# A change to a kernel

A Trainium2 kernel in Tile. Each change is traced through the code before it is run; then its result is given, and at the end why.

## The kernel

This version passes the check below.

~~~python
from contextlib import ExitStack
import concourse.bass as bass
import concourse.tile as tile
from concourse import mybir
from concourse.masks import make_identity
from concourse._compat import with_exitstack
F32 = mybir.dt.float32
BF16 = mybir.dt.bfloat16
FP8 = mybir.dt.float8e3
I32 = mybir.dt.int32
U32 = mybir.dt.uint32
U16 = mybir.dt.uint16
U8 = mybir.dt.uint8
AF = mybir.ActivationFunctionType
ALU = mybir.AluOpType
AX = mybir.AxisListType
P = 128
N_TOK, TOK_D = 32, 300
N_MH, EMB = 20, 64
ROW = EMB + 1
D1, D2, D3 = 1024, 512, 256
TOK_GROUP = 2
TOK_LAG = 3
TOK_BUFS = 6
HOT_BUFS = 2
FETCH_FROM = 4
FETCH_STEPS = 16.5
FETCH_AHEAD = {1: 25.0, 2: 19.5}
COLUMN_AHEAD = 4
COLUMN_LAG = 1
LOADS = 32
ROW_BYTES = 4 * TOK_D
WAKE = 27
EARLY = 3
BLOCK = 256
LAYER_TILES = 3
TWOS, ONES = 12, 8
SLOTS = 2 * LAYER_TILES
FRONT_STEPS = 24
FRONT_PACE = 2.0
TILE_STEPS = 10.4
TILE_STEPS_SUMS = 8.5
TILE_STEPS_LAST = 9.0
STORE_LAG = 2
HALF = P // 2
UPPER = 256.0
COUNT = 64.0
N_SMALL = 3 * N_MH + 4
ONEHOT = 6
SPLIT = 7
PART = 3 * SPLIT
STEPS = -(-HALF // ONEHOT)
TABLE_PACE = 1.5
LAYER_TIME = 2.5
SMALL = ("e1", "o4", "e2", "e3", "o1", "o2", "o3")
WIDE_IN_FRONT = ("mh1", "mh3", "oh2", "oh4")
COLUMN = {f: k * ROW for k, f in enumerate(("e1", "e2", "e3", "o1", "o2", "o3", "o4"))}
TOK_AT = 7 * ROW
WIDE_AT = COLUMN["o4"]
G_COLS = TOK_AT + TOK_D
IDX_MH = N_TOK
IDX_COLS = N_TOK + N_SMALL
@with_exitstack
def kernel_body(
    ctx: ExitStack,
    tc: tile.TileContext,
    idx: bass.AP,
    word: bass.AP,
    mh1: bass.AP,
    mh2: bass.AP,
    mh3: bass.AP,
    oh1: bass.AP,
    oh2: bass.AP,
    oh3: bass.AP,
    oh4: bass.AP,
    w1: bass.AP,
    b1: bass.AP,
    w2: bass.AP,
    b2: bass.AP,
    w3: bass.AP,
    b3: bass.AP,
    wd: bass.AP,
    bd: bass.AP,
    out: bass.AP,
):
    nc = tc.nc
    B = out.shape[0]
    NSUB, N = BLOCK // P, LAYER_TILES * P
    M1, M2, M3 = D1 // P, D2 // P, D3 // P
    tables = {"e1": mh1, "o4": oh4, "e2": mh2, "e3": mh3, "o1": oh1, "o2": oh2, "o3": oh3}
    slices, n_h = {}, 0
    for f in SMALL:
        n = -(-tables[f].shape[0] // P)
        slices[f] = (n_h, n_h + n)
        n_h += n
    tokp = ctx.enter_context(tc.tile_pool(name="tok", bufs=TOK_BUFS))
    const = ctx.enter_context(tc.tile_pool(name="const", bufs=1))
    idxp = ctx.enter_context(tc.tile_pool(name="idx", bufs=4))
    keyp = ctx.enter_context(tc.tile_pool(name="keys", bufs=1))
    scp = ctx.enter_context(tc.tile_pool(name="sc", bufs=2))
    ohp = ctx.enter_context(tc.tile_pool(name="onehot", bufs=HOT_BUFS))
    cp = ctx.enter_context(tc.tile_pool(name="counts", bufs=2))
    fp = ctx.enter_context(tc.tile_pool(name="fetched", bufs=2))
    gp = ctx.enter_context(tc.tile_pool(name="g", bufs=3))
    wp = ctx.enter_context(tc.tile_pool(name="wide", bufs=2))
    xp = ctx.enter_context(tc.tile_pool(name="x", bufs=1))
    hp = ctx.enter_context(tc.tile_pool(name="h", bufs=1))
    ps_h = ctx.enter_context(tc.tile_pool(name="ps_h", bufs=2, space=bass.MemoryType.PSUM))
    ps_c = ctx.enter_context(tc.tile_pool(name="ps_c", bufs=2, space=bass.MemoryType.PSUM))
    ps_g = ctx.enter_context(tc.tile_pool(name="ps_g", bufs=1, space=bass.MemoryType.PSUM))
    ps_v = ctx.enter_context(tc.tile_pool(name="ps_v", bufs=1, space=bass.MemoryType.PSUM))
    chunk_rows = [
        [(0, 300, 428)],
        [(0, 428, 556)],
        [(0, 556, 684)],
        [(1, 684, 748), (1 + EMB, 0, TOK_D - 2 * P)],
        [(0, TOK_D - 2 * P, TOK_D - P)],
        [(0, TOK_D - P, TOK_D)],
    ]
    chunk_k = [max(at + b - a for at, a, b in rows) for rows in chunk_rows]
    chunk_at = [1, 1 + 2 * ROW, 1 + 4 * ROW, WIDE_AT, G_COLS - 2 * P, G_COLS - P]
    NK = len(chunk_rows)
    N_EARLY = 3
    ident = const.tile([P, P], F32, name="ident")
    make_identity(nc, ident)
    ident_bf = const.tile([P, P], BF16, name="ident_bf")
    nc.vector.tensor_copy(ident_bf, ident)
    scale = const.tile([P, NK], F32, name="scale")
    nc.vector.memset(scale, 1.0)
    nc.vector.memset(scale[:, 0:1], 1.0 / N_MH)
    nc.vector.memset(scale[0:EMB, 1:2], 1.0 / N_MH)
    nc.vector.memset(scale[:, 4:6], 1.0 / N_TOK)
    nc.vector.tensor_reduce(scale[:, 3:4], ident[:, 0 : 1 + EMB], AX.X, ALU.add)
    nc.vector.tensor_scalar(
        scale[:, 3:4], scale[:, 3:4], 1.0 - 1.0 / N_TOK, 1.0 / N_TOK, op0=ALU.mult, op1=ALU.add
    )
    own = ps_v.tile([P, 512], F32, name="own")
    tok_sum = own[:, 128 : 128 + TOK_D]
    iota_i = keyp.tile([P, n_h], I32, name="iota_i", tag="low")
    nc.gpsimd.iota(iota_i, pattern=[[1, n_h]], base=0, channel_multiplier=0)
    iota_s = keyp.tile([P, n_h], BF16, name="iota_s", tag="keys")
    nc.vector.tensor_copy(iota_s, iota_i)
    nc.vector.tensor_copy(own[:, 0 : n_h // 2], iota_s.bitcast(F32))
    iota = own[:, 0 : n_h // 2].bitcast(BF16)
    first = const.tile([P, 2, N_SMALL], I32, name="first")
    lookups = [("e1", N_MH), ("e2", N_MH), ("e3", N_MH), ("o1", 1), ("o2", 1), ("o3", 1), ("o4", 1)]
    at = 0
    for f, n in lookups:
        nc.vector.memset(first[:, :, at : at + n], slices[f][0])
        at += n
    terms = const.tile([P, n_h, 3 * ROW], BF16, name="terms")
    minus_count = const.tile([P, P], BF16, name="minus_count")
    nc.vector.tensor_single_scalar(minus_count, ident, -1.0 / COUNT, op=ALU.mult)
    zeros = const.tile([P, ROW], F32, name="zeros")
    nc.vector.memset(zeros, 0.0)
    def load_tables(part0, tag):
        raw = hp.tile([P, PART, ROW], F32, name="raw", tag=tag)
        for f in SMALL:
            table, (h0, h1) = tables[f], slices[f]
            full, rest = divmod(table.shape[0], P)
            a, b = max(h0, part0), min(h0 + full, part0 + PART)
            if a < b:
                nc.sync.dma_start(
                    out=raw[:, a - part0 : b - part0, :],
                    in_=table[(a - h0) * P : (b - h0) * P, :].rearrange("(h p) d -> p h d", p=P),
                )
            if rest and part0 <= h0 + full < part0 + PART:
                nc.sync.dma_start(out=raw[rest:P, h0 + full - part0, :], in_=zeros[rest:P, :])
                nc.sync.dma_start(out=raw[0:rest, h0 + full - part0, :], in_=table[full * P :, :])
        return raw
    def convert_tables():
        tags = ("even", "odd")
        parts = range(0, n_h, PART)
        raws = [load_tables(parts[k], tags[k]) for k in range(2)]
        yield
        pieces = []
        for k, part0 in enumerate(parts):
            for at in range(part0, min(part0 + PART, n_h), SPLIT):
                pieces.append((k, at, min(at + SPLIT, part0 + PART, n_h)))
        def term(p, c):
            _, a, b = pieces[p]
            return terms[:, a:b, c * ROW : (c + 1) * ROW]
        def rows(p):
            k, a, b = pieces[p]
            return raws[k][:, a - parts[k] : b - parts[k], :]
        def make(p, c):
            if c == 0:
                nc.scalar.activation(term(p, 0), rows(p), AF.Copy, scale=COUNT)
                return
            _, a, b = pieces[p]
            left = ps_h.tile([P, SPLIT, ROW], F32, name="left", tag="ph")[:, 0 : b - a, :]
            nc.tensor.matmul(left, ident, rows(p), start=True, stop=False)
            for k in range(c):
                nc.tensor.matmul(left, minus_count, term(p, k), start=False, stop=(k == c - 1))
            nc.scalar.activation(term(p, c), left, AF.Copy, scale=COUNT)
        for step in range(len(pieces) + 2):
            for c in (2, 1, 0):
                if 0 <= step - c < len(pieces):
                    make(step - c, c)
            k, _, b = pieces[min(max(step - 2, 0), len(pieces) - 1)]
            if step >= 2 and b in parts and k + 2 < len(parts):
                raws.append(load_tables(parts[k + 2], tags[k % 2]))
            yield 1
    w1_sb = const.tile([P, NK, D1], F32, name="w1_sb")
    w2_sb = const.tile([P, M1, D2], F32, name="w2_sb")
    w3_sb = const.tile([P, M2, D3], F32, name="w3_sb")
    wd_sb = const.tile([P, M3], F32, name="wd_sb")
    b1_sb = const.tile([P, M1], F32, name="b1_sb")
    b2_sb = const.tile([P, M2], F32, name="b2_sb")
    b3_sb = const.tile([P, M3], F32, name="b3_sb")
    bd_sb = const.tile([1, 1], F32, name="bd_sb")
    def load_weights():
        nc.vector.memset(w1_sb[0:1, 3, :], 0.0)
        for k, rows in enumerate(chunk_rows):
            for at, a, b in rows:
                nc.sync.dma_start(out=w1_sb[at : at + b - a, k, :], in_=w1[a:b, :])
        nc.sync.dma_start(out=w2_sb, in_=w2.rearrange("(k p) m -> p k m", p=P))
        nc.sync.dma_start(out=w3_sb, in_=w3.rearrange("(k p) m -> p k m", p=P))
        for sb, dram in ((wd_sb, wd), (b1_sb, b1), (b2_sb, b2), (b3_sb, b3), (bd_sb, bd)):
            nc.sync.dma_start(out=sb, in_=dram)
    g_of = {}
    def features(t):
        if t not in g_of:
            g_of[t] = gp.tile([P, G_COLS], F32, name="g")
        return g_of[t]
    n_groups = N_TOK // TOK_GROUP
    n_all = B // P * n_groups + TOK_LAG
    summed = set()
    token_indices = {}
    def add_up(t, q, rows):
        a, b = rows
        if q == 0:
            nc.vector.tensor_add(tok_sum, a, b)
        else:
            nc.vector.tensor_add(tok_sum, tok_sum, a)
            to = tok_sum
            if q == n_groups - 1:
                to = features(t)[:, TOK_AT:G_COLS]
                summed.add(t)
            nc.vector.tensor_add(to, tok_sum, b)
    def tokens():
        under_way = []
        for n in range(n_all):
            if n < n_all - TOK_LAG:
                t, q = divmod(n, n_groups)
                it = token_indices[t // NSUB][:, t % NSUB, :].bitcast(U32)
                tok_rows = tokp.tile([P, TOK_GROUP * TOK_D], F32, name="tok_rows")
                rows = []
                for r in range(TOK_GROUP):
                    j = q * TOK_GROUP + r
                    if j == N_TOK - 1 and t in fetched:
                        rows.append(fetched.pop(t))
                        continue
                    rows.append(tok_rows[:, r * TOK_D : (r + 1) * TOK_D])
                    nc.gpsimd.indirect_dma_start(
                        out=rows[-1],
                        out_offset=None,
                        in_=word,
                        in_offset=bass.IndirectOffsetOnAxis(ap=it[:, j : j + 1], axis=0),
                    )
                under_way.append((t, q, rows))
            if n >= TOK_LAG:
                add_up(*under_way.pop(0))
            yield 1
    fetched, columns = {}, {}
    word_bytes = word.bitcast(U8).rearrange("n d -> (n d)").unsqueeze(0)
    def load_column(t):
        columns[t] = fp.tile([1, P], I32, name="column")
        nc.sync.dma_start(
            out=columns[t], in_=idx[t * P : (t + 1) * P, N_TOK - 1 : N_TOK].rearrange("n o -> o n")
        )
    def column_offsets(t):
        column = columns[t]
        low = ROW_BYTES & -ROW_BYTES
        nc.vector.tensor_single_scalar(column, column, ROW_BYTES // low, op=ALU.mult)
        nc.vector.tensor_single_scalar(column, column, low.bit_length() - 1, op=ALU.logical_shift_left)
    def fetch(t):
        rows = fp.tile([P, TOK_D], F32, name="fetched").bitcast(U8)
        column = columns.pop(t)
        for p0 in range(0, P, LOADS):
            _, values = nc.values_load_multi_w_load_instructions(
                column[:, p0 : p0 + LOADS],
                engines=[mybir.EngineType.SP],
                min_val=0,
                max_val=(word.shape[0] - 1) * ROW_BYTES,
                skip_runtime_bounds_check_because="the indices are rows of the table",
            )
            for i, value in enumerate(values):
                p = p0 + i
                nc.sync.dma_start(out=rows[p : p + 1, :], in_=word_bytes[:, bass.ds(value, ROW_BYTES)])
                if p == P - 1:
                    fetched[t] = rows.bitcast(F32)
                yield 1
    def load_indices(blk):
        b0 = blk * BLOCK
        it = idxp.tile([P, NSUB, N_TOK], I32, name="it")
        nc.sync.dma_start(
            out=it, in_=idx[b0 : b0 + BLOCK, 0:N_TOK].rearrange("(s p) c -> p s c", p=P)
        )
        ix = keyp.tile([P, 2, N_SMALL], I32, name="ix")
        nc.sync.dma_start(
            out=ix, in_=idx[b0 : b0 + BLOCK, IDX_MH:IDX_COLS].rearrange("(p f) c -> p f c", f=2)
        )
        token_indices[blk] = it
        return ix
    def lookup_keys(ix):
        low = keyp.tile([P, 2, N_SMALL], I32, name="low", tag="low")
        nc.vector.tensor_single_scalar(low, ix, P - 1, op=ALU.bitwise_and)
        nc.vector.tensor_single_scalar(ix, ix, 7, op=ALU.logical_shift_right)
        keys = keyp.tile([P, 2, 2 * N_SMALL], BF16, name="keys", tag="keys")
        view = keys.rearrange("p w (f c) -> p w f c", f=2)
        nc.vector.tensor_copy(view[:, 0], low)
        nc.vector.tensor_add(view[:, 1], ix, first)
        return keys
    def key_columns(keys):
        two = ps_c.tile([P, 2, 512], F32, name="pc")
        pk = two[:, 0, 0:P].bitcast(BF16).rearrange("p (w c) -> p w c", w=2)
        for w in range(2):
            nc.tensor.transpose(pk[:, w, :], keys[:, w, :], ident_bf)
        sc = scp.tile([P, P, 2, 2], BF16, name="sc")
        def evict():
            nc.vector.tensor_copy(
                sc.rearrange("p c w d -> p w c d"), pk.unsqueeze(3).to_broadcast([P, 2, P, 2])
            )
        return sc, evict
    def one_hots(sc, s, i):
        b = i * ONEHOT
        rows = min(ONEHOT, HALF - b)
        hot = ohp.tile([P, 2 * ONEHOT, n_h], BF16, name="hot")
        shape = [P, 2 * rows, n_h // 2, 2]
        at = s * HALF + b
        nc.vector.tensor_tensor(
            hot[:, 0 : 2 * rows, :].rearrange("p i (n d) -> p i n d", d=2),
            iota.rearrange("p (n d) -> p n d", d=2).unsqueeze(1).to_broadcast(shape),
            sc[:, at : at + rows].rearrange("p b w d -> p (b w) d").unsqueeze(2).to_broadcast(shape),
            ALU.is_equal,
        )
        upper = hot.rearrange("p (k w) n -> p k w n", w=2)[HALF:P, 0:rows, 0, 0:P]
        nc.scalar.activation(upper, upper, AF.Copy, scale=UPPER)
        return hot
    def counts(cnt, hot, i):
        b = i * ONEHOT
        rows = min(ONEHOT, HALF - b)
        n = rows // 2
        pc = ps_c.tile([P, 2, 512], F32, name="pc")
        for k in range(rows):
            at = k % n * n_h
            nc.tensor.matmul(
                pc[:, k // n, at : at + n_h], hot[:, 2 * k, 0:P], hot[:, 2 * k + 1, :], start=True, stop=True
            )
        nc.scalar.activation(
            cnt[:, :, b : b + rows].rearrange("l h (g k) -> l h g k", g=2),
            pc[:, :, 0 : n * n_h].rearrange("l g (k h) -> l h g k", h=n_h),
            AF.Copy,
        )
    def field_columns(g, pair):
        a, b = COLUMN[pair[0]], COLUMN[pair[-1]]
        by_field = g[:, 0:TOK_AT].rearrange("p (f d) -> p f d", d=ROW)
        return by_field[:, a // ROW : b // ROW + 1 : max((b - a) // ROW, 1)]
    def small_sums(t, cnt):
        by_slice = cnt.bitcast(FP8)
        for i in (0, 2, 4, 6):
            pair = SMALL[i : i + 2]
            n = len(pair)
            pg = ps_g.tile([P, 2, 3 * ROW], F32, name="pg")
            def evict(pair=pair, n=n, pg=pg):
                nc.vector.tensor_reduce(
                    field_columns(features(t), pair),
                    pg[:, 0:n, :].rearrange("p f (c d) -> p f d c", c=3),
                    AX.X,
                    ALU.add,
                )
            for j, f in enumerate(pair):
                h0, h1 = slices[f]
                for h in range(h0, h1):
                    nc.tensor.matmul(
                        pg[:, j, :], by_slice[:, h, :], terms[:, h, :], start=(h == h0), stop=(h == h1 - 1)
                    )
                    yield evict if f == pair[-1] and h == h1 - 1 else None
    def wide_term(g):
        wide = wp.tile([P, 1], F32, name="wide")
        nc.vector.tensor_reduce(
            wide,
            g[:, 2 * ROW - 1 : 8 * ROW - 1].rearrange("p (c d) -> p c d", d=2 * ROW)[:, :, 0:2],
            AX.XY,
            ALU.add,
        )
        nc.vector.tensor_add(g[:, WIDE_AT : WIDE_AT + 1], wide, g[:, 0:1])
    x_ring = xp.tile([P, SLOTS, NK, P], F32, name="x")
    class Block:
        def __init__(self, first, n):
            self.first, self.n, self.missing = first, n * P, NK * n
            at = first % SLOTS
            self.x = x_ring[:, at : at + n]
        def transpose(self, t, ks):
            at = t - self.first
            g = features(t)
            n = 3
            banks = len(ks) // n
            if banks > 1:
                two = ps_c.tile([P, 2, 512], F32, name="pc")
            else:
                two = ps_h.tile([P, 1, n * P], F32, name="pt", tag="ph")
            pt = two[:, :, 0 : n * P].rearrange("p a (c b) -> p a c b", c=n)
            for j, k in enumerate(ks):
                c = chunk_at[k]
                nc.tensor.transpose(pt[:, j // n, j % n, :], g[:, c : c + P], ident)
            self.missing -= len(ks)
            def evict():
                nc.vector.tensor_tensor(
                    self.x[:, at, ks[0] : ks[-1] + 1, :].rearrange("p (a c) b -> p a c b", a=banks),
                    pt,
                    scale[:, ks[0] : ks[-1] + 1]
                    .rearrange("p (a c) -> p a c", a=banks)
                    .unsqueeze(3)
                    .to_broadcast([P, banks, n, P]),
                    ALU.mult,
                )
            return evict
        def chunk(self, k):
            return self.x[: chunk_k[k], :, k, :]
        def wide(self):
            return self.x[0:1, :, 3, :]
    def early_part(block):
        part = []
        for pair in range(2):
            two = ps_c.tile([P, 2, 512], F32, name="pc")
            part += [two[:, 0, :], two[:, 1, :]]
        part.append(ps_g.tile([P, 2, 3 * ROW], F32, name="pg").rearrange("p f d -> p (f d)"))
        for m, to in enumerate(part):
            for k in range(N_EARLY):
                nc.tensor.matmul(
                    to[:, 0 : block.n],
                    w1_sb[: chunk_k[k], k, m * P : (m + 1) * P],
                    block.chunk(k)[:, 0],
                    start=(k == 0),
                    stop=False,
                )
        return part
    pending, rows_out, stores = [], [], []
    def flush_rows():
        while rows_out:
            rows_out.pop(0)()
    def flush_stores(all_of_them=False):
        for entry in list(stores):
            entry[0] -= 1
            if all_of_them or entry[0] < 0:
                stores.remove(entry)
                entry[1]()
    def flush_outputs():
        while pending:
            pending.pop(0)()
    def N_of(src):
        return src.shape[-1] * (src.shape[1] if len(src.shape) == 3 else 1)
    def layer(dst, weights, bias, srcs, n_out, part=None):
        n = N_of(srcs[0])
        for m in range(n_out):
            begun = part is not None and m < len(part)
            ph = part[m] if begun else ps_h.tile([P, N], F32, name="ph", tag="ph")
            for k, src in enumerate(srcs):
                if begun and k < N_EARLY:
                    continue
                if k == len(srcs) - 1:
                    flush_outputs()
                to = ph[:, 0:n]
                if len(src.shape) == 3:
                    to = to.rearrange("p (a b) -> p a b", b=P)
                nc.tensor.matmul(
                    to,
                    weights[: src.shape[0], k, m * P : (m + 1) * P],
                    src,
                    start=(k == 0),
                    stop=(k == len(srcs) - 1),
                )
                if k < len(srcs) - 1:
                    yield 1
            def evict(m=m, ph=ph):
                nc.scalar.activation(dst[:, m, 0:n], ph[:, 0:n], AF.Relu, bias=bias[:, m : m + 1])
            pending.append(evict)
            yield 1
    def mlp(block, part=None):
        n = block.n
        flush_rows()
        h1 = hp.tile([P, M1, N], F32, name="h1", tag="odd")
        yield from layer(h1, w1_sb, b1_sb, [block.chunk(k) for k in range(NK)], M1, part)
        h2 = hp.tile([P, M2, N], F32, name="h2", tag="even")
        yield from layer(h2, w2_sb, b2_sb, [h1[:, k, 0:n] for k in range(M1)], M2)
        flush_outputs()
        h3 = hp.tile([P, M3, N], F32, name="h3", tag="odd")
        yield from layer(h3, w3_sb, b3_sb, [h2[:, k, 0:n] for k in range(M2)], M3)
        po = ps_h.tile([1, N], F32, name="po", tag="ph")
        for k in range(M3):
            if k == M3 - 1:
                flush_outputs()
            nc.tensor.matmul(
                po[:, 0:n], wd_sb[:, k : k + 1], h3[:, k, 0:n], start=(k == 0), stop=(k == M3 - 1)
            )
            yield 1
        def finish():
            y = block.wide()
            nc.vector.tensor_add(y, po[:, 0:n].rearrange("o (a b) -> o a b", b=P), y)
            nc.scalar.activation(y, y, AF.Sigmoid, bias=bd_sb)
            b0 = block.first * P
            def store():
                nc.sync.dma_start(out=out[b0 : b0 + n, :].rearrange("(a b) o -> o a b", b=P), in_=y)
            stores.append([STORE_LAG, store])
        rows_out.append(finish)
    class Paced:
        def __init__(self, gen, size=1):
            self.gen, self.size, self.done = gen, size, 0
        def to(self, size):
            while self.done < size:
                work = next(self.gen, self)
                if work is self:
                    return
                self.done += (work or 0) * self.size
        def finish(self):
            for _ in self.gen:
                pass
    n_of = {f: slices[f][1] - slices[f][0] for f in SMALL}
    sizes_of_pairs = [sum(n_of[f] for f in SMALL[i : i + 2]) for i in (0, 2, 4, 6)]
    large = -(-sizes_of_pairs[1] // 6)
    early_sums = {1: sizes_of_pairs[0], 9: sizes_of_pairs[2], **{i: large for i in range(3, 7)}}
    early_sums[7] = sizes_of_pairs[1] - 5 * large
    late_sums = {2: large, 10: sizes_of_pairs[3]}
    sums_done = [0]
    for i in range(STEPS):
        sums_done.append(min(sums_done[-1] + early_sums.get(i, 0) + late_sums.get(i, 0), n_h))
    later = []
    def run_sums(gen, n, step, due):
        for _ in range(n):
            evict = next(gen, None)
            if evict:
                later.append((due, evict))
    def flush(step):
        for entry in [e for e in later if e[0] <= step]:
            later.remove(entry)
            entry[1]()
    tiles = B // P
    n_steps = tiles * STEPS + WAKE
    mlp_work = NK * M1 + M1 * M2 + M2 * M3 + M3
    sizes = [LAYER_TILES] * ((tiles - 2 * TWOS - ONES) // LAYER_TILES) + [2] * TWOS + [1] * ONES
    ends = [n for k, size in enumerate(sizes) for n in [sum(sizes[: k + 1])] * size]
    block_of = {}
    front = FRONT_STEPS * FRONT_PACE
    pace = (n_all - front) / (n_steps - FRONT_STEPS)
    def tokens_by(step):
        return min(FRONT_PACE * step, front + pace * (step - FRONT_STEPS))
    def summed_at(t):
        n = n_groups * (t + 1) + TOK_LAG
        return n / FRONT_PACE if n < front else FRONT_STEPS + (n - front) / pace
    fetches = [(summed_at(t) - FETCH_AHEAD[t % 3], t) for t in range(FETCH_FROM, tiles) if t % 3]
    fetching = []
    def speed(step):
        left = n_steps - step
        return 1 / (TILE_STEPS if left > WAKE else TILE_STEPS_SUMS if left > STEPS + EARLY else TILE_STEPS_LAST)
    def start(block):
        layers = Paced(mlp(block), LAYER_TIME * block.n / P)
        layers.total = mlp_work * layers.size
        return layers
    def block_for(t):
        if t not in block_of:
            n = ends[t] - t
            block = Block(t, n)
            block_of.update({t + k: block for k in range(n)})
        return block_of[t]
    ctx.enter_context(tc.manual_schedule())
    ix = load_indices(0)
    toks = Paced(tokens())
    tables_on_chip = convert_tables()
    next(tables_on_chip)
    tables_on_chip = Paced(tables_on_chip)
    sc, evict = key_columns(lookup_keys(ix))
    evict()
    hot = one_hots(sc, 0, 0)
    layers, cnt, sums, waiting, complete = None, None, None, [], []
    for step in range(n_steps):
        t, i = divmod(step, STEPS)
        s = t % NSUB
        blk = t // NSUB + 1
        more = blk * NSUB < tiles
        if i == 0:
            sums = small_sums(t - 1, cnt) if 1 <= t <= tiles else None
            if t < tiles:
                if s == 0 and t:
                    sc = next_sc
                cnt = cp.tile([P, n_h, HALF], U16, name="cnt", tag="counts")
        if t < tiles:
            hot_now = hot
            if more and s == 0 and i == 0:
                ix = load_indices(blk)
            if more and s == 0 and i == 8:
                next_keys = lookup_keys(ix)
            if i < STEPS - 1:
                hot = one_hots(sc, s, i + 1)
            elif t + 1 < tiles:
                hot = one_hots(next_sc if s == NSUB - 1 else sc, (s + 1) % NSUB, 0)
            flush_outputs()
            counts(cnt, hot_now, i)
            tables_on_chip.to(TABLE_PACE * (step - 2))
            if t == 1 and i == STEPS - 1:
                load_weights()
        else:
            flush_outputs()
        if sums:
            run_sums(sums, early_sums.get(i, 0), step, step)
        outputs = list(rows_out)
        if waiting and step >= waiting[0][0]:
            _, k, ks = waiting[0]
            if k in summed or ks[0] < N_EARLY and k == tiles - 1:
                waiting.pop(0)
                block = block_for(k)
                later.append((step, block.transpose(k, ks)))
                if not block.missing:
                    complete.append(block)
        if complete and layers is None:
            flush(step)
            block = complete.pop(0)
            layers, target = start(block), 0
        for at, t_f in fetches:
            if step == int(at) - COLUMN_AHEAD:
                load_column(t_f)
            if step == int(at) - COLUMN_LAG:
                column_offsets(t_f)
            if step == int(at):
                fetching.append((at, Paced(fetch(t_f))))
        for at, rows in list(fetching):
            rows.to(P * (step + 1 - at) / FETCH_STEPS)
            if step + 1 - at >= FETCH_STEPS:
                rows.finish()
                fetching.remove((at, rows))
        toks.to(tokens_by(step + 1))
        if t < tiles and more and s == 1 and i == (5 if t > 1 else 9):
            next_sc, evict = key_columns(next_keys)
            later.append((step, evict))
        ahead = 0
        if sums:
            ahead = n_h * (i + 1) / STEPS - sums_done[i + 1]
        if layers:
            target += mlp_work * LAYER_TIME * speed(step)
            layers.to(target + ahead)
            if layers.done >= layers.total:
                layers.finish()
                target -= layers.total
                layers = start(complete.pop(0)) if complete else None
        if sums:
            run_sums(sums, late_sums.get(i, 0), step, step + 1)
        flush(step)
        if outputs and rows_out[: len(outputs)] == outputs:
            flush_rows()
        flush_stores()
        if i == 0 and 2 <= t <= tiles + 1:
            wide_term(features(t - 2))
            if t - 2 < tiles - 1:
                waiting.append((step + 2, t - 2, range(NK)))
            else:
                waiting.append((step + 1, t - 2, range(N_EARLY)))
                waiting.append((step + 2, t - 2, range(N_EARLY, NK)))
        if step == n_steps - EARLY:
            part = early_part(block_of[tiles - 1])
    while complete or layers:
        if layers:
            layers.finish()
        layers = Paced(mlp(complete.pop(0))) if complete else None
    for _, k, ks in waiting:
        block = block_for(k)
        block.transpose(k, ks)()
    Paced(mlp(block, part)).finish()
    flush_rows()
    flush_stores(True)
def kernel(**inputs):
    import numpy as np
    import concourse.bacc as bacc
    from concourse.bass_utils import run_bass_kernel_spmd
    a = {k: np.asarray(v) for k, v in inputs.items()}
    def w(name):
        return a["L0_rec_" + name]
    batch = a["r_token_idx"].shape[0]
    indices = [a["r_token_idx"], a["r_mh1_idx"], a["r_mh2_idx"], a["r_mh3_idx"]]
    indices += [a[f"r_oh{i}_idx"][:, None] for i in (1, 2, 3, 4)]
    laid = {"idx": np.concatenate(indices, axis=1), "word_emb": w("word_emb")}
    for t in ("mh1", "mh2", "mh3", "oh1", "oh2", "oh3", "oh4"):
        row = [w("emb_" + t), w("wide_" + t)]
        laid[t] = np.concatenate(row[::-1] if t in WIDE_IN_FRONT else row, axis=1)
    for i in (1, 2, 3):
        laid[f"W{i}"] = w(f"W{i}")
        laid[f"b{i}"] = w(f"b{i}").reshape(-1, P).T
    laid["Wd"] = w("Wd").reshape(-1, P).T
    laid["bd"] = w("bd").reshape(1, 1)
    nc = bacc.Bacc("TRN2", target_bir_lowering=False, num_devices=1)
    arrays, args = {}, []
    for name, x in laid.items():
        x = np.ascontiguousarray(x)
        arrays[f"in_{name}_dram"] = x
        args.append(
            nc.dram_tensor(
                f"in_{name}_dram", x.shape, mybir.dt.from_np(x.dtype), kind="ExternalInput"
            ).ap()
        )
    args.append(nc.dram_tensor("out_0_dram", (batch, 1), F32, kind="ExternalOutput").ap())
    with tile.TileContext(nc) as tc:
        kernel_body(tc, *args)
    r = run_bass_kernel_spmd(nc, [arrays], core_ids=[0])
    return r.results[0]["out_0_dram"]
~~~

## The check

Each version is built for the chip and then run in the instruction-level simulator with its race detector on. The run must end, and the outputs must be finite and agree with the reference within bounds. A version can fail by a data race, a semaphore race, a deadlock, NaN or inf, wrong values, a read of memory that it has not written, or a refusal by the build. The simulator fills memory that was never written with NaN and refuses most reads of bytes that still belong to an earlier tile. Tile gives a tile its slot at its first write; tiles of one tag take their slots in the order in which the code first writes them, while other ready work may be reordered; a deadlock over slots is found when the kernel is built.

## Change 1, to the kernel above

~~~diff
--- before.py
+++ after.py
@@ -461,6 +461,8 @@
                 if begun and k < N_EARLY:
                     continue
                 if k == len(srcs) - 1:
+                    if m:
+                        flush_rows()
                     flush_outputs()
                 to = ph[:, 0:n]
                 if len(src.shape) == 3:
@@ -475,31 +477,37 @@
                 if k < len(srcs) - 1:
                     yield 1
             def evict(m=m, ph=ph):
-                nc.scalar.activation(dst[:, m, 0:n], ph[:, 0:n], AF.Relu, bias=bias[:, m : m + 1])
+                nc.scalar.activation(dst()[:, m, 0:n], ph[:, 0:n], AF.Relu, bias=bias[:, m : m + 1])
             pending.append(evict)
             yield 1
     def mlp(block, part=None):
         n = block.n
-        flush_rows()
-        h1 = hp.tile([P, M1, N], F32, name="h1", tag="odd")
+        hidden = {}
+        def h(name, m, tag):
+            def get():
+                if name not in hidden:
+                    hidden[name] = hp.tile([P, m, N], F32, name=name, tag=tag)
+                return hidden[name]
+            return get
+        h1, h2, h3 = h("h1", M1, "odd"), h("h2", M2, "even"), h("h3", M3, "odd")
         yield from layer(h1, w1_sb, b1_sb, [block.chunk(k) for k in range(NK)], M1, part)
-        h2 = hp.tile([P, M2, N], F32, name="h2", tag="even")
-        yield from layer(h2, w2_sb, b2_sb, [h1[:, k, 0:n] for k in range(M1)], M2)
+        yield from layer(h2, w2_sb, b2_sb, [h1()[:, k, 0:n] for k in range(M1)], M2)
         flush_outputs()
-        h3 = hp.tile([P, M3, N], F32, name="h3", tag="odd")
-        yield from layer(h3, w3_sb, b3_sb, [h2[:, k, 0:n] for k in range(M2)], M3)
-        po = ps_h.tile([1, N], F32, name="po", tag="ph")
-        for k in range(M3):
-            if k == M3 - 1:
-                flush_outputs()
-            nc.tensor.matmul(
-                po[:, 0:n], wd_sb[:, k : k + 1], h3[:, k, 0:n], start=(k == 0), stop=(k == M3 - 1)
-            )
-            yield 1
+        yield from layer(h3, w3_sb, b3_sb, [h2()[:, k, 0:n] for k in range(M2)], M3)
         def finish():
+            po = ps_h.tile([1, N], F32, name="po", tag="ph")
+            po = po[:, 0:n].rearrange("o (a b) -> o a b", b=P)
             y = block.wide()
-            nc.vector.tensor_add(y, po[:, 0:n].rearrange("o (a b) -> o a b", b=P), y)
-            nc.scalar.activation(y, y, AF.Sigmoid, bias=bd_sb)
+            nc.tensor.matmul(po, ident[0:1, 0:1], y, start=True, stop=False)
+            for k in range(M3):
+                nc.tensor.matmul(
+                    po,
+                    wd_sb[:, k : k + 1],
+                    h3()[:, k, 0:n].rearrange("p (a b) -> p a b", b=P),
+                    start=False,
+                    stop=(k == M3 - 1),
+                )
+            nc.scalar.activation(y, po, AF.Sigmoid, bias=bd_sb)
             b0 = block.first * P
             def store():
                 nc.sync.dma_start(out=out[b0 : b0 + n, :].rearrange("(a b) o -> o a b", b=P), in_=y)
@@ -538,7 +546,7 @@
             entry[1]()
     tiles = B // P
     n_steps = tiles * STEPS + WAKE
-    mlp_work = NK * M1 + M1 * M2 + M2 * M3 + M3
+    mlp_work = NK * M1 + M1 * M2 + M2 * M3
     sizes = [LAYER_TILES] * ((tiles - 2 * TWOS - ONES) // LAYER_TILES) + [2] * TWOS + [1] * ONES
     ends = [n for k, size in enumerate(sizes) for n in [sum(sizes[: k + 1])] * size]
     block_of = {}
@@ -613,10 +621,9 @@
                 later.append((step, block.transpose(k, ks)))
                 if not block.missing:
                     complete.append(block)
-        if complete and layers is None:
-            flush(step)
-            block = complete.pop(0)
-            layers, target = start(block), 0
+                    completed = step
+        if complete and layers is None and step > completed:
+            layers, target = start(complete.pop(0)), 0
         for at, t_f in fetches:
             if step == int(at) - COLUMN_AHEAD:
                 load_column(t_f)
@@ -666,6 +673,7 @@
         block = block_for(k)
         block.transpose(k, ks)()
     Paced(mlp(block, part)).finish()
+    flush_outputs()
     flush_rows()
     flush_stores(True)
 def kernel(**inputs):
~~~

### Trace

1. Hunks in order.
 - `layer`, last k: `if m: flush_rows()` is put before `flush_outputs()`. It touches `rows_out` and, through `finish`, tag "ph" of `ps_h` (2 slots).
 - `evict` writes `dst()`. `h1`, `h2`, `h3` become getters that create tiles in `hp` (1 slot per tag, "odd" and "even").
 - `mlp` loses its `flush_rows()` at the start and its `po` loop.
 - `finish` now allocates `po` from tag "ph", adds y by a matmul with `ident[0:1, 0:1]`, adds `M3` = 2 matmuls on `wd_sb`, and applies the sigmoid from PSUM.
 - `mlp_work` drops `M3`: 6*8 + 8*4 + 4*2 = 88.
 - A start from idle waits for `step > completed`, and its `flush(step)` is gone.
 - A `flush_outputs()` is added before the last `flush_rows()`.

2. Operands of `finish`. `po` is one partition by at most 384 fp32, within one 2 KiB bank. The y matmul has K = 1, with both operands on partition 0. The `wd_sb[:, k : k + 1]` matmul has K = 128 and M = 1, and the output shapes agree at [1, a, 128]. The flags run start, then add, then add with stop on k = 1. ACT reads PSUM and writes SBUF, which is allowed. Dropping the `tensor_add` leaves the sum unchanged. These operands close as legal.

3. Are the lazy tiles ever named before a write? `[h1()[:, k, 0:n] ...]` is evaluated when layer 2 starts. By then the evicts of m = 0..6 have been emitted, so `h1` exists. Column 7 is read at k = 7, after `flush_outputs()` on the last k. `h2()` follows an explicit `flush_outputs()`. In `finish`, `h3()` needs both evicts of layer 3. Inside the loop the step's `flush_outputs()`, or the one at m = 0's last k of the next block, comes first. At the end the added `flush_outputs()` does. This closes.

4. Tag "odd" has one slot, shared by the old `h3` and the new `h1`. The new `h1` gets its slot at the evict of m = 0. The old `h3` is last read by the `po` matmuls in `finish`. So that first evict waits for the `po` matmuls in `finish`, and emitting `finish` ahead of it is the safe order. That accounts for `flush_rows()` standing ahead of `flush_outputs()` at m = 1, and for skipping m = 0, where the last evict of `h3` may still be pending. The "odd" order holds on this path, but it ties `finish` to a moment when the evict of m = 0 has not been emitted.

5. What does `ps_h` hold at that moment? If block b+1 runs through m = 1 in one call of `layers.to`:
 - matmuls 1..6: `ph` of m = 0 takes slot A; its evict goes to `pending`.
 - matmul 7 (m = 1, k = 0): `ph` of m = 1 takes slot B.
 - matmul 12 (k = 5): `flush_rows()` first, and `po` is written as a third tile of tag "ph".
 Slot A is released by the ACT evict of m = 0, still in `pending`. Slot B is released after later matmuls and a later evict. `finish` emits `nc.scalar.activation(y, po, AF.Sigmoid, bias=bd_sb)`, and only afterwards does `flush_outputs()` emit the evict of m = 0. The Trainium skill says the ScalarE queue is strict FIFO and that matmuls run in program order. The cycle is: `po` matmul waits for evict m = 0; that evict is behind the sigmoid on ACT; the sigmoid waits for `po`. The evict of m = 0 also needs "odd" back from `h3`, which the `po` matmuls read.

6. Can the other flush avoid this? In the main loop, `outputs = list(rows_out)` is taken at the start of the step and `flush_rows()` comes after `layers.to`. Let block b finish in step S and b+1 be started there by `start(complete.pop(0))`. In S+1, `flush_outputs()` empties the old evicts, `layers.to` runs b+1, and then `finish` is emitted. With 7 to 11 matmuls done, slots A and B are both taken, m = 0 is pending, and `po` is again third. With 1 to 6 done only slot A is taken and `po` gets B. So the question is whether seven matmuls fit in step S+1.

7. Counts. The target grows by 88*2.5/10.4 = 21.15 per step, and a matmul counts 2.5 times the tiles of its block.
 - 3-tile block: 7 matmuls need a size above 45. The usual 21 to 42 gives 3 to 6, which is safe, and `finish` is out in S+1.
 - 2-tile block: 7 need more than 30; with a carried remainder this can happen.
 - 1-tile block: 7 need more than 15. With no remainder and `ahead` = 0, 21.15/2.5 gives 9 matmuls, beyond six.

8. Do 1-tile blocks follow one another without an idle gap? `ONES = 8`, so the last eight blocks have one tile. `STEPS` = 11 steps bring one tile. The last 2-tile block needs about 20.8 steps, while the first 1-tile block is complete about 11 steps after it, so that block already waits in `complete` when its predecessor ends. Until the last `WAKE` = 27 steps each further one takes 10.4 of 11 steps, recovering only about 0.6 of a backlog near 10. Most of the eight are therefore started inside step S with a `finish` outstanding.

9. Can `ahead` keep every one of these at six or fewer? At S, target + ahead exceeded total - 2.5. The next limit is therefore above -2.5 + 21.15 + n_h/11 minus the sums of that step. `n_h` lies between 128 (`0:P` of `hot`) and 170 (3*n_h within 512), so n_h/11 is at least 11.6. In a step without sums, such as i = 0 or 8, the limit is above 30, which means 12 or more matmuls and the path of step 5. In a step with a large share of sums it may be small. The table sizes are left out, so each phase cannot be computed. But the carried remainder varies and the phase moves from block to block, so staying at six throughout would be a coincidence.

10. The remaining paths. The tail loop also drains blocks with `layers.finish()` and no step between, so a `finish` outstanding there would meet step 5 directly. The last `mlp(block, part)` is different: m = 0..4 use `part`, not "ph", so `po` at m = 1 finds a slot. The `completed` test reads a name assigned in the same place that first fills `complete`, and a transpose evict is flushed by the end of its step, so the next step's start reads written x.

11. Weighing. No illegal operand and no unwritten read was found. The fault is three live "ph" tiles on two slots, with the evict that frees one queued behind a sigmoid that needs the third. It is expected at one of the back-to-back small blocks, and slot cycles are found when the kernel is built. What remains uncertain is the exact pacing. The forecast is a deadlock over `ps_h`.

Verdict before the run: it deadlocks (chance of passing: 10 in 100).

### Result

The version deadlocked.

~~~text
DeadlockException: Deadlock detected!
Tile po_72308 (needed by I-72309, InstMatmult from kernel.py::501) is waiting for a slot of tag 'ph' of pool 'ps_h' (bufs=2); all of that tag's slots are held by ph_72297, ph_72304.
Tile tok_rows_72544 (needed by I-72547, InstDMACopy from kernel.py::255) is waiting for a slot of tag 'tok_rows' (without tag= or offset=, a tile's tag is its name) of pool 'tok' (bufs=6); all of that tag's slots are held by tok_rows_72280, tok_rows_72288, tok_rows_72402, tok_rows_72437, tok_rows_72446, tok_rows_72487.
If the tiles on a line above must be live at the same time, raise bufs= for their tag or give some of them another tag.
  line 709, in kernel: with tile.TileContext(nc) as tc:
~~~

## Trying a fix

Step 5 found it: `po_72308` waits at the y matmul (line 501) while `ph_72297` and `ph_72304` are m = 0 and m = 1. The `tok_rows` line is likely downstream. `finish` must come before m = 1 opens, after the `h3` evicts: at m = 0's last k.

~~~diff
--- before.py
+++ after.py
@@ -462,7 +462,6 @@
                     continue
                 if k == len(srcs) - 1:
-                    if m:
-                        flush_rows()
                     flush_outputs()
+                    flush_rows()
                 to = ph[:, 0:n]
                 if len(src.shape) == 3:
~~~

At m = 0's last k only the new m = 0 tile is live in `ph`; the flushed `h3` evict releases the other slot for `po`. Its readers of `h3` precede the first `h1` evict, so "odd" stays ordered. Later calls find `rows_out` empty. The last tile's three-chunk transpose also takes a `ph` slot, but its evict is on VectorE and needs no sigmoid. A fault hidden behind the first, in the tail, is the remaining risk. Chance of passing: 87 in 100.

The patched version passed the check.

The run confirms that `po` finds a slot once `finish` is emitted at m = 0's last k; the patched version was not run on a chip. The try credits step 5, but "`ph_72297` and `ph_72304`" lie eleven and four ids before `po`, which leaves room for six matmuls of m = 0 and at most three of m = 1, so the flush is step 6's. The patch cures the fault, and gives up the skip of m = 0: where the last `h3` evict is still pending there, as between blocks in the tail, `po` follows it directly. The head of m = 1 would also do.

## Why change 1 failed

The rule comes from the message and the code: a tag with two slots takes a third tile only if the evict that frees one does not wait, on its engine, behind a reader of that third tile. Before the change, `mlp` wrote `po` itself, before the next block's first `ph`, and opened with `flush_rows()`, so `finish` allocated nothing and was emitted before the next block began.

On a chip. The build stops while the instructions are being ordered, so no program exists and nothing reaches a chip.

The trace in hindsight. Steps 5 and 6 decided it: the slot cycle is that of step 5, and the ids fit the late flush of step 6. Step 4 holds in that the evict of m = 0 waits for the `po` matmuls in `finish`, and the patched version emits `finish` before it. The tail path of step 10 stands on its stated condition, a `finish` outstanding; the failing run did not reach it. Step 9 rested on the left-out table sizes and on a guess about phases; the result confirms that the slots filled, not at which block.

To carry over. When a deferred closure begins to allocate a PSUM tile from a shared tag, count that tag's live tiles at every place that flushes the closure, and check that a slot is free there. Where, as here, `tc.manual_schedule()` keeps each engine in the order of the code, an evict that is emitted only after the closure's own reader on that engine cannot free one; nor can an evict that waits for a tile the closure still reads.
